# A change to a kernel

A Trainium2 kernel in raw Bass. Each change is traced through the code before it is run; then its result is given, and at the end why.

## The inputs

From the reference program:

~~~python
kernel_name = 'mk_vit_tower_cls_d2_tok_img768_r4_31c7b2'
~~~

The reference program's inputs, by name, type and shape:

~~~text
x: float32 [32, 3, 128, 128]
cls_tok: float32 [1, 1, 192]
L0_tok_a1_n1g: float32 [147]
L0_tok_a1_n1b: float32 [147]
L0_tok_a1_kqvw: float32 [147, 192]
L0_tok_a1_kqvb: float32 [192]
L0_tok_a1_projw: float32 [64, 64]
L0_tok_a1_projb: float32 [64]
L0_tok_a1_n2g: float32 [64]
L0_tok_a1_n2b: float32 [64]
L0_tok_a1_w1: float32 [64, 64]
L0_tok_a1_b1: float32 [64]
L0_tok_a1_w2: float32 [64, 64]
L0_tok_a1_b2: float32 [64]
L0_tok_a1_w: float32 [32, 64]
L0_tok_a2_n1g: float32 [576]
L0_tok_a2_n1b: float32 [576]
L0_tok_a2_kqvw: float32 [576, 192]
L0_tok_a2_kqvb: float32 [192]
L0_tok_a2_projw: float32 [64, 64]
L0_tok_a2_projb: float32 [64]
L0_tok_a2_n2g: float32 [64]
L0_tok_a2_n2b: float32 [64]
L0_tok_a2_w1: float32 [64, 64]
L0_tok_a2_b1: float32 [64]
L0_tok_a2_w2: float32 [64, 64]
L0_tok_a2_b2: float32 [64]
L0_tok_a2_w: float32 [32, 64]
L0_tok_proj_w: float32 [576, 192]
L0_tok_proj_b: float32 [192]
L0_attn_QW_w: float32 [192, 192]
L0_attn_QW_b: float32 [192]
L0_attn_KW_w: float32 [192, 192]
L0_attn_KW_b: float32 [192]
L0_attn_VW_w: float32 [192, 192]
L0_attn_VW_b: float32 [192]
L0_attn_OW_w: float32 [192, 192]
L0_attn_OW_b: float32 [192]
L0_ffn_ln1_g: float32 [192]
L0_ffn_ln1_b: float32 [192]
L0_ffn_qkv_w: float32 [576, 192]
L0_ffn_proj_w: float32 [192, 192]
L0_ffn_proj_b: float32 [192]
L0_ffn_ln2_g: float32 [192]
L0_ffn_ln2_b: float32 [192]
L0_ffn_gate_w: float32 [8, 192]
L0_ffn_gate_b: float32 [8]
L0_ffn_w1: float32 [8, 768, 192]
L0_ffn_b1: float32 [8, 768]
L0_ffn_w2: float32 [8, 192, 768]
L0_ffn_b2: float32 [8, 192]
L1_attn_A_w1: float32 [192, 384]
L1_attn_A_b1: float32 [384]
L1_attn_A_w2: float32 [384, 16]
L1_attn_A_b2: float32 [16]
L1_attn_B_w1: float32 [192, 384]
L1_attn_B_b1: float32 [384]
L1_attn_B_w2: float32 [384, 16]
L1_attn_B_b2: float32 [16]
L1_attn_C_w1: float32 [192, 384]
L1_attn_C_b1: float32 [384]
L1_attn_C_w2: float32 [384, 16]
L1_attn_C_b2: float32 [16]
L1_attn_d_w1: float32 [192, 192]
L1_attn_d_b1: float32 [192]
L1_attn_d_w2: float32 [192, 192]
L1_attn_d_b2: float32 [192]
L1_attn_D_param: float32 [192]
L1_attn_log_dt: float32 [192]
L1_ffn_Wg: float32 [8, 192]
L1_ffn_bg: float32 [8]
L1_ffn_W1: float32 [8, 469, 192]
L1_ffn_W2: float32 [8, 469, 192]
L1_ffn_W3: float32 [8, 192, 469]
~~~

## The kernel

This version passes the check below. Parts that the changes do not touch are left out, as marked.

~~~python
from contextlib import ExitStack
import concourse.bass as bass
from concourse import mybir
from concourse.alu_op_type import AluOpType as ALU
ACT = mybir.ActivationFunctionType
F32 = mybir.dt.float32
I32, U32 = mybir.dt.int32, mybir.dt.uint32
AX_X = mybir.AxisListType.X
PARTS = 128
BANK = 512
IMAGES, CHANNELS, SIDE = 32, 3, 128
EMB, FEATS = 64, 32
EPS = 1e-5
def dram(ap, offset, dims):
    return bass.AP(ap.tensor, offset, [list(d) for d in dims])
# ... lines 16 to 18 left out
def wait(eng, sem, n):
    if not isinstance(n, int) or n > 0:
        eng.wait_ge(sem, n)
class Stage:
    def __init__(self, nc, ctx, name):
        self.nc, self.ctx, self.name = nc, ctx, name
    def sbuf(self, name, shape, dtype=F32):
        return self.ctx.enter_context(self.nc.sbuf_tensor(f"{self.name}_{name}", shape, dtype))
    def psum(self):
        return self.ctx.enter_context(self.nc.psum_tensor(f"{self.name}_psum", [PARTS, 8 * BANK], F32))
    def sem(self, name):
        return self.nc.alloc_semaphore(name=f"{self.name}_{name}")
# ... lines 31 to 64 left out
def performer(nc, name, src, dst, w, first, image=None):
# ... lines 66 to 75 left out
    COLS = 256
    with ExitStack() as ctx:
        st = Stage(nc, ctx, name)
        ps = st.psum()
        ident = st.sbuf("ident", [PARTS, PARTS])
# ... lines 81 to 115 left out
        with ExitStack() as ctx2:
# ... lines 117 to 129 left out
            g2 = s2.sbuf("g2", [PARTS, 1])
# ... lines 131 to 137 left out
            pad = PaddedImage(nc, s2, image, src) if first else None
# ... lines 139 to 181 left out
            def _(act):
                if first:
                    pad.inside(act, s_sent)
                    pad.edges(act)
                    pad.arrived(act)
                act.wait_ge(s_ready, 1)
                for i in range(early):
                    load(act, i, i)
            @block.gpsimd
            def _(pool):
                make_identity(nc, pool, ident, s_id)
# ... lines 193 to 274 left out
        G = st.sbuf("G", [PARTS, tiles // 2, PARTS])
# ... lines 276 to 293 left out
        def live(i):
            return 0 <= i < steps if isinstance(i, int) else True
        def schedule(eng, body):
            for t in range(6):
                body(t, t % 2)
            with eng.Fori(6, steps, 2) as t:
                body(t, 0)
                body(t + 1, 1)
            for t in range(steps, steps + 4):
                body(t, t % 2)
        block = ctx.enter_context(nc.Block())
# ... lines 305 to 326 left out
            def body(t, p):
                if live(t) and not (isinstance(t, int) and t < early):
                    load(sp, t, p)
                if isinstance(t, int) and t == 1:
                    border()
                if live(t - 4):
                    store(t - 4, p)
# ... lines 334 to 467 left out
        def _(act):
            def body(t, p):
# ... lines 470 to 482 left out
                def squares(q):
# ... lines 484 to 492 left out
                    nc.scalar.copy(v1[:, tl, 0:EMB], KQ[q][:, :, 2 * EMB:3 * EMB]).then_inc(s["v"], 1)
                if live(m) and quads == 2:
                    squares(0)
                if live(k):
                    act.wait_ge(s["kv"], k + 1)
                    kv = KV.rearrange("p (i f) -> p i f", f=FEATS)
                    nc.scalar.copy(kvT[:].rearrange("p (i r) f -> p i r f", i=own), spread(kv, 2, 4 // own)).then_inc(s["kvs"], 1)
                if live(k):
                    act.wait_ge(s["qt"], k + 1)
                    nc.scalar.copy(RQ[:, 256:256 + PARTS * quads], bank(7)[:, 256:256 + PARTS * quads]).then_inc(s["rq"], 1)
                if live(l):
                    act.wait_ge(s["yt"], l + 1)
                    nc.scalar.copy(yT[:].rearrange("p t c -> p (t c)"), bank(7, half)).then_inc(s["yts"], 1)
                if live(l):
                    act.wait_ge(s["m1"], l + 1)
                    nc.scalar.activation(G[:].rearrange("p t c -> p (t c)"), bank(0, half), ACT.Gelu, bias=b1[:, 0:1]).then_inc(s["gelu"], 1)
# ... lines 509 to 512 left out
        def _(pe):
            def main_transposes(m):
# ... lines 515 to 517 left out
                for q in range(nt):
                    c0, rows = ktiles[0] if first else ktiles[q]
# ... lines 520 to 621 left out
def patches(nc, name, image, rows_c, dst, w):
    quads, tiles, steps = 2, 8, IMAGES
    KERN, MAIN, REM, SLOT = 147, 126, 21, 32
    COLS = 256
# ... lines 626 to 630 left out
    with ExitStack() as ctx:
        st = Stage(nc, ctx, name)
        ps = st.psum()
        ident = st.sbuf("ident", [PARTS, PARTS])
# ... lines 635 to 647 left out
        s = {n: st.sem(n) for n in names}
# ... lines 649 to 651 left out
        def copy(eng, i, p):
            eng.dma_start(dram(rows_c, i * IMG + 2 * LINE, [(SIDE, CHANNELS), (LINE, SIDE), (1, SIDE)]),
                          dram(image, i * (CHANNELS * SIDE * SIDE), [(SIDE * SIDE, CHANNELS), (SIDE, SIDE), (1, SIDE)])).then_inc(s["copied%d" % p], 16)
# ... lines 655 to 662 left out
        with ExitStack() as ctx2:
            s2 = Stage(nc, ctx2, name + "_prep")
            s_w, s_v, s_id, s_ready, s_small, s_clear, s_mask, s_raw, s_gain, s_mean, s_wide, s_kq, s_kqs, s_feat, s_wb, s_b1, s_row, s_gb, s_pad = (
                s2.sem(n) for n in ("w", "v", "id", "ready", "small", "clear", "mask", "raw", "gain", "mean", "wide", "kq", "kqs", "feat", "wb", "b1", "row", "gb", "pad"))
            gb = s2.sbuf("gb", [2, KERN])
# ... lines 668 to 683 left out
            g2 = s2.sbuf("g2", [PARTS, 1])
# ... lines 685 to 689 left out
            def _(sp):
                ctx2.enter_context(nc.allow_non_contiguous_dma(reason="columns of a few hundred gains and biases"))
                sp.wait_ge(s_wide, 1)
                for n, frm in enumerate(("n1g", "n1b")):
                    sp.dma_start(gb[n:n + 1, :], dram(w[frm], 0, [(1, 1), (1, KERN)])).then_inc(s_gb, 16)
# ... lines 695 to 716 left out
            def _(act):
                copy(act, 0, 0)
                act.wait_ge(s["edge"], 1)
                for end in (0, SIDE + 2):
                    act.dma_start(dram(rows_c, end * LINE, [(IMG, IMAGES), (1, 2 * LINE)]), zeros[:]).then_inc(s_pad, 16)
                copy(act, 1, 1)
                act.wait_ge(s_pad, 32)
                for i in range(EARLY):
                    act.wait_ge(s["edge"], i + 2)
                    load(act, i, i)
            @block.gpsimd
            def _(pool):
                make_identity(nc, pool, ident, s_id)
                nc.gpsimd.memset(w1[:], 0.0).then_inc(s_clear, 1)
                nc.gpsimd.memset(w2[:], 0.0).then_inc(s_clear, 1)
                nc.gpsimd.memset(projw1[:], 0.0).then_inc(s_clear, 1)
                nc.gpsimd.memset(pbcol[:], 0.0).then_inc(s_clear, 1)
                nc.gpsimd.memset(C64[:], 0.0).then_inc(s_mask, 1)
                pool.wait_ge(s_mask, 1)
                for b in range(2):
                    nc.gpsimd.memset(C64[EMB * b:EMB * b + EMB, EMB * b:EMB * b + EMB], -1.0 / EMB).then_inc(s_mask, 1)
            @block.vector
            def _(dve):
# ... lines 740 to 756 left out
                dve.wait_ge(s_gb, 16 * NG)
# ... lines 758 to 784 left out
                nc.vector.tensor_scalar(w1[:], w1[:], g2[:, 0:1], None, ALU.mult).then_inc(s_row, 1)
# ... lines 786 to 847 left out
        G = st.sbuf("G", [PARTS, tiles // 2, PARTS])
# ... lines 849 to 862 left out
        def live(i):
            return 0 <= i < steps if isinstance(i, int) else True
        def schedule(eng, body, end=steps):
            for t in range(6):
                body(t, t % 2)
            with eng.Fori(6, end, 2) as t:
                body(t, 0)
                body(t + 1, 1)
            for t in range(end, steps + 4):
                body(t, t % 2)
        block = ctx.enter_context(nc.Block())
# ... lines 874 to 887 left out
            def body(t, p):
                if live(t + 1) and not (isinstance(t, int) and t < EARLY - 1):
                    copy(sp, t + 1, 1 - p)
                if live(t) and not (isinstance(t, int) and t < EARLY):
                    load(sp, t, p)
                if isinstance(t, int) and t == 1:
                    border()
                if live(t - 4):
                    store(t - 4, p)
# ... lines 897 to 1006 left out
        def _(act):
            def body(t, p):
                m, k, l = t - 1, t - 2, t - 3
                if live(m):
                    act.wait_ge(s["trans"], 3 * m + 1)
                    nc.scalar.copy(RQ[:, 0:256], bank(3)[:, 0:256]).then_inc(s["rem"], 1)
                    for q in range(quads):
                        act.wait_ge(s["trans"], 3 * m + 2 + q)
                        nc.scalar.copy(hT[0:MAIN, q, :], ps[0:MAIN, q * BANK:(q + 1) * BANK]).then_inc(s["tback"], 1)
# ... lines 1016 to 1019 left out
                def squares(q):
# ... lines 1021 to 1028 left out
                    nc.scalar.copy(v1[1 - p][:, tl, 0:EMB], KQ[q][:, :, 2 * EMB:3 * EMB]).then_inc(s["v"], 1)
                if live(m):
                    squares(0)
                if live(k):
                    act.wait_ge(s["kv"], k + 1)
                    nc.scalar.copy(kvT[:], spread(KV, 1, 4)).then_inc(s["kvs"], 1)
                if live(k):
                    act.wait_ge(s["qt"], k + 1)
                    nc.scalar.copy(RQ[:, 256:256 + PARTS * quads], bank(7)[:, 256:256 + PARTS * quads]).then_inc(s["rq"], 1)
                if live(l):
                    act.wait_ge(s["yt"], l + 1)
                    nc.scalar.copy(yT[:].rearrange("p t c -> p (t c)"), bank(7, half)).then_inc(s["yts"], 1)
                if live(l):
                    act.wait_ge(s["m1"], l + 1)
                    nc.scalar.activation(G[:].rearrange("p t c -> p (t c)"), bank(0, half), ACT.Gelu, bias=b1[:, 0:1]).then_inc(s["gelu"], 1)
# ... lines 1044 to 1157 left out
DIM, SEQ, HALF = 192, 65, 96
TOKENS = IMAGES * SEQ
TILE, NTILE = 104, 20
def project(nc, src, dst, w, b, cls):
    steps, dim, taps = IMAGES // 2, 576, 9
    ktiles = [(128 * k, 128) for k in range(4)] + [(512, 65)]
    with ExitStack() as ctx:
        st = Stage(nc, ctx, "proj")
        ps = st.psum()
        ident = st.sbuf("ident", [PARTS, PARTS])
# ... lines 1168 to 1170 left out
        XT = st.sbuf("XT", [PARTS, 5, PARTS])
        O = [st.sbuf(f"O{p}", [PARTS, DIM]) for p in range(2)]
        s_w, s_id, s_ones, s_cls = st.sem("w"), st.sem("id"), st.sem("ones"), st.sem("cls")
        s_in = [st.sem(f"in{p}") for p in range(DEPTH)]
        s_out = [st.sem(f"out{p}") for p in range(2)]
        s_t, s_ts, s_t5, s_mm, s_o = st.sem("t"), st.sem("ts"), st.sem("t5"), st.sem("mm"), st.sem("o")
        block = ctx.enter_context(nc.Block())
# ... lines 1178 to 1202 left out
        def _(pool):
            make_identity(nc, pool, ident, s_id)
            for x in X:
                last = nc.gpsimd.memset(x[:, dim:], 1.0)
            last.then_inc(s_ones, 1)
        @block.tensor
        def _(pe):
            pe.wait_ge(s_id, 2)
            pe.wait_ge(s_ones, 1)
            for i in range(steps + 1):
                if i < steps:
# ... lines 1214 to 1216 left out
                    for k, (c0, rows) in enumerate(ktiles):
                        nc.tensor.transpose(ps[0:rows, PARTS * k:PARTS * k + PARTS], X[i % DEPTH][:, c0:c0 + rows], ident[:]).then_inc(s_t, 1)
# ... lines 1219 to 1229 left out
        def _(act):
            for i in range(steps):
                act.wait_ge(s_t, 5 * i + 4)
                nc.scalar.copy(XT[:, 0:4, :].rearrange("p k c -> p (k c)"), ps[:, 0:BANK]).then_inc(s_ts, 1)
        @block.vector
        def _(dve):
            for i in range(steps):
                dve.wait_ge(s_t, 5 * i + 5)
                nc.vector.tensor_copy(XT[0:EMB + 1, 4, :], ps[0:EMB + 1, BANK:BANK + PARTS]).then_inc(s_t5, 1)
                dve.wait_ge(s_mm, i + 1)
                wait(dve, s_out[i % 2], 16 * (i // 2))
                nc.vector.tensor_copy(O[i % 2][:], ps[:, (2 + i % 2) * BANK:(2 + i % 2) * BANK + DIM]).then_inc(s_o, 1)
# ... lines 1242 to 1253 left out
def attention(nc, name, src, raw, rows, known, stats, w, second):
    HG = 6
    with ExitStack() as ctx:
        st = Stage(nc, ctx, name)
        ident = st.sbuf("ident", [PARTS, PARTS])
# ... lines 1259 to 1266 left out
        with ExitStack() as ctx2:
# ... lines 1268 to 1275 left out
            s_w, s_mask, s_own, s_t, s_ts, s_b, s_c, s_g, s_qk, s_e, s_v, s_vs = (
                s2.sem(n) for n in ("w", "mask", "own", "t", "ts", "b", "c", "g", "qk", "e", "v", "vs"))
            COLS, NCH, WB = 416, 5, 4
# ... lines 1279 to 1318 left out
            def _(pe):
# ... lines 1320 to 1334 left out
                if second:
                    pe.wait_ge(s_g, 5)
# ... lines 1337 to 1357 left out
            def _(act):
# ... lines 1359 to 1362 left out
                if second:
                    act.wait_ge(s_t, 5)
                    for m in range(3):
                        nc.scalar.copy(WT[HALF:HALF + 1, 1, m, :], ps[HALF:HALF + 1, (WB + m) * BANK:(WB + m) * BANK + DIM]).then_inc(s_g, 1)
                    for kb in range(2):
                        nc.scalar.activation(WT[0:HALF, kb, 0:3, :], WT[0:HALF, kb, 0:3, :], ACT.Identity, scale=g[:, kb:kb + 1]).then_inc(s_g, 1)
# ... lines 1369 to 1374 left out
            def _(dve):
                if second:
                    nc.vector.memset(bpad[:], 0.0).then_inc(s_c, 1)
                nc.vector.memset(oT[HALF:HALF + 1, :, :], 1.0)
                dve.wait_ge(s_mask, 3)
                for e in range(2):
                    nc.vector.reduce_sum(own[:, e:e + 1], mask[:, e::2], axis=AX_X).then_inc(s_own, 1)
                norm.normalise(dve)
                for n, (mat, g_, c) in enumerate(jobs):
                    dve.wait_ge(s_qk, n + 1)
                    nc.vector.tensor_copy((qT, kT)[mat][:, g_, COLS * c:COLS * c + COLS], ps[0:HALF, (WB + n % 4) * BANK:(WB + n % 4) * BANK + COLS]).then_inc(s_e, 1)
        with ExitStack() as ctx2:
# ... lines 1387 to 1405 left out
            s = {n: s2.sem(n) for n in names}
# ... lines 1407 to 1412 left out
            def _(pool):
                for t in range(PAIRS + 2):
                    n, m = t - 1, t - 2
                    if 0 <= n < PAIRS:
                        pool.wait_ge(s["rs"], n + 1)
                        wait(pool, s["pt"], 3 * (n - 1))
                        nc.gpsimd.tensor_tensor(P[n % 2][:], E[n % 2][:], spread(rs[n % 2][:], 2, SEQ), ALU.mult).then_inc(s["p"], 1)
                    if 0 <= m < PAIRS:
                        pool.wait_ge(s["lT"], 1)
                        wait(pool, s["av"], m - 1)
                        nc.gpsimd.tensor_copy(pT[m % 2][:, :, :, MAIN], lateP[:, 2 * m * SLOTS:2 * (m + 1) * SLOTS].rearrange("p (n s) -> p s n", n=2)).then_inc(s["late"], 1)
# ... lines 1424 to 1461 left out
            def _(act):
                for t in range(PAIRS + 3):
# ... lines 1464 to 1473 left out
                    if t == 0:
                        act.wait_ge(s["lsc"], 1)
                        nc.scalar.copy(lateS[:], bL).then_inc(s["lcol"], 1)
# ... lines 1477 to 1479 left out
                    if t == 2:
                        act.wait_ge(s["lback"], 1)
                        nc.scalar.copy(lateP[:], bL).then_inc(s["lT"], 1)
# ... lines 1483 to 1537 left out
        with ExitStack() as ctx2:
            s2 = Stage(nc, ctx2, name + "_last")
            ps = s2.psum()
            s_pr, s_res = s2.sem("pr"), s2.sem("res")
            block = ctx2.enter_context(nc.Block())
            @block.tensor
            def _(pe):
                for i in range(NTILE):
                    wait(pe, s_res, i - 7)
                    for kb in range(2):
                        last = nc.tensor.matmul(ps[0:TILE, (i % 8) * BANK:(i % 8) * BANK + DIM], oT[0:HALF + kb, kb, TILE * i:TILE * i + TILE],
                                                WT[0:HALF + kb, kb, 3, :], start=(kb == 0), stop=(kb == 1))
                    last.then_inc(s_pr, 1)
            @block.vector
            def _(dve):
                for i in range(NTILE):
                    dve.wait_ge(s_pr, i + 1)
                    nc.vector.tensor_tensor(rows[:, i, :], ps[0:TILE, (i % 8) * BANK:(i % 8) * BANK + DIM], rows[:, i, :], ALU.add).then_inc(s_res, 1)
                    if i >= 1:
                        dve.wait_ge(s_res, i)
                        nc.vector.bn_stats(stats[:, i - 1, :], rows[:, i - 1, :])
                dve.wait_ge(s_res, NTILE)
                nc.vector.bn_stats(stats[:, NTILE - 1, :], rows[:, NTILE - 1, :])
STATE = 16
class NormedColumns:
# ... lines 1563 to 1565 left out
    def __init__(self, nc, st, ps, src, rows, xT, ident, xn, affine=None, raw=None, known=None):
        self.nc, self.ps, self.src, self.rows, self.xT, self.ident, self.xn = nc, ps, src, rows, xT, ident, xn
# ... lines 1568 to 1573 left out
        self.gb = st.sbuf("norm_gb", [HALF, 2, 2])
        self.loaded, self.gains, self.ident_done, self.consts, self.stat, self.moment, self.root, self.normed, self.in_psum, self.turned = (
            st.sem("norm_" + n) for n in ("loaded", "gains", "ident", "consts", "stat", "moment", "root", "normed", "in_psum", "turned"))
    def load(self, sp):
        if self.src is not None:
            sp.dma_start(self.rows[:], dram(self.src, 0, [(DIM, TILE), (TILE * DIM, NTILE), (1, DIM)])).then_inc(self.loaded, 16)
        if self.affine:
            with self.nc.allow_non_contiguous_dma(reason="columns of the norm's gain and bias"):
                for n in range(2):
                    for kb in range(2):
                        sp.dma_start(self.gb[:, n, kb:kb + 1], dram(self.affine[n], HALF * kb, [(1, HALF), (1, 1)])).then_inc(self.gains, 16)
# ... lines 1585 to 1612 left out
    def turn(self, pe, then=None):
# ... lines 1614 to 1626 left out
    def copy(self, act):
        if self.affine:
            act.wait_ge(self.gains, 64)
        for n in range(self.COPIES):
            g, kb = n // 2, n % 2
            act.wait_ge(self.in_psum, n + 1)
            out = self.xT[0:HALF, kb, self.PER * TILE * g:self.PER * TILE * (g + 1)]
            got = self.ps[0:HALF, (1 + n % self.BANKS) * BANK:(1 + n % self.BANKS) * BANK + self.PER * TILE]
            if self.affine:
                self.nc.scalar.activation(out, got, ACT.Identity, scale=self.gb[:, 0, kb:kb + 1], bias=self.gb[:, 1, kb:kb + 1]).then_inc(self.turned, 1)
            else:
                self.nc.scalar.copy(out, got).then_inc(self.turned, 1)
def state_space(nc, name, rows, known, stats, gains, bandc, w):
    GROUP = 4 * SEQ
# ... lines 1641 to 1643 left out
    COLS = IMAGES * SPAN
# ... lines 1645 to 1653 left out
    with ExitStack() as ctx:
        st = Stage(nc, ctx, name)
        ident = st.sbuf("ident", [PARTS, PARTS])
# ... lines 1657 to 1662 left out
        s_rep = st.sem("rep")
        with ExitStack() as ctx2:
            s2 = Stage(nc, ctx2, name + "_mlp")
            xT = s2.sbuf("xT", [HALF + 1, 2, TOKENS])
            W1 = s2.sbuf("W1", [HALF + 1, 2, 1344])
# ... lines 1668 to 1676 left out
            hid = [s2.sbuf(f"hid{p}", [PARTS, NL1, GROUP]) for p in range(2)]
            BC = s2.sbuf("BC", [32 + STATE, COLS])
            ratio = s2.sbuf("ratio", [HALF, 2, TOKENS])
            G = s2.sbuf("G", [HALF, 2, COLS])
# ... lines 1681 to 1683 left out
            s_w, s_l1, s_act, s_l2, s_e2, s_sc, s_dt, s_c, s_edge, s_one, s_dtr, s_sel, s_exp, s_cl, s_ln, s_gain, s_skip = (
                s2.sem(n) for n in ("w", "l1", "act", "l2", "e2", "sc", "dt", "c", "edge", "one", "dtr", "sel", "exp", "cl", "ln", "gain", "skip"))
# ... lines 1686 to 1689 left out
            def _(sp):
# ... lines 1691 to 1694 left out
                for m in "ABCd":
                    wide = DIM if m == "d" else 2 * DIM
                    sp.dma_start(W1[0:HALF, :, c:c + wide], dram(w[m + "_w1"], 0, [(wide, HALF), (HALF * wide, 2), (1, wide)])).then_inc(s_w, 16)
                    sp.dma_start(W1[HALF:HALF + 1, 1, c:c + wide], dram(w[m + "_b1"], 0, [(wide, 1), (1, wide)])).then_inc(s_w, 16)
# ... lines 1699 to 1718 left out
                for kb in range(2):
                    sp.wait_ge(s_gain, kb + 1)
                    sp.dma_start(dram(gains, kb * HALF * COLS, [(COLS, HALF), (1, COLS)]), G[:, kb, :]).then_inc(s_sc, 16)
                sp.wait_ge(s_sc, 64)
            @block.gpsimd
            def _(pool):
# ... lines 1725 to 1732 left out
                nc.gpsimd.memset(G[:].rearrange("p k (i c) -> p k i c", c=SPAN)[:, :, :, 0:1], 0.0).then_inc(s_edge, 1)
# ... lines 1734 to 1765 left out
            def l1(ft):
                return (PARTS * ft, PARTS) if ft < 9 else (9 * PARTS + HALF * (ft - 9), HALF)
            @block.tensor
            def _(pe):
# ... lines 1770 to 1773 left out
                def layer2(g):
                    pe.wait_ge(s_act, NL1 * (g + 1))
                    wait(pe, s_e2, NB2 * g)
                    for k in range(3):
                        for i, (_, slot, ft) in enumerate(slots):
                            last = nc.tensor.matmul(ps[32 * slot:32 * slot + STATE, 4 * BANK:4 * BANK + GROUP], W2[:, i, k, :], hid[g % 2][:, ft + k, :],
                                                    start=(k == 0), stop=(k == 2))
                            if k == 2:
                                last.then_inc(s_l2, 1)
                    for mb in range(2):
# ... lines 1784 to 1786 left out
                        last.then_inc(s_l2, 1)
                for g in range(groups):
                    for ft in range(NL1):
                        c0, rows_ = l1(ft)
# ... lines 1791 to 1796 left out
                        last.then_inc(s_l1, 1)
# ... lines 1798 to 1801 left out
            def _(act):
# ... lines 1803 to 1807 left out
                def evacuate2(g):
                    act.wait_ge(s_l2, NL2 * g + 3)
# ... lines 1810 to 1819 left out
                    for mb in range(2):
                        act.wait_ge(s_l2, NL2 * g + 4 + mb)
                        nc.scalar.activation(ratio[:, mb, GROUP * g:GROUP * (g + 1)], ps[0:HALF, (5 + mb) * BANK:(5 + mb) * BANK + GROUP], ACT.Identity,
                                             bias=b2d[:, mb:mb + 1]).then_inc(s_e2, 1)
                for g in range(groups):
                    for ft in range(NL1):
                        _, rows_ = l1(ft)
                        n = NL1 * g + ft
                        act.wait_ge(s_l1, n + 1)
                        if g >= 2 and ft == 0:
                            act.wait_ge(s_l2, NL2 * (g - 1))
                        nc.scalar.activation(hid[g % 2][0:rows_, ft, :], ps[0:rows_, (n % 4) * BANK:(n % 4) * BANK + GROUP],
                                             ACT.Silu).then_inc(s_act, 1)
# ... lines 1833 to 1841 left out
        with ExitStack() as ctx2:
# ... lines 1843 to 1849 left out
            s_gr = [s2.sem(f"gr{p}") for p in range(NEWEST)]
            s_e, s_coef, s_x, s_scan, s_prod, s_acc, s_ev, s_lay, s_ld = (
                s2.sem(n) for n in ("e", "coef", "x", "scan", "prod", "acc", "ev", "lay", "ld"))
# ... lines 1853 to 1877 left out
            def _(pool):
                pool.wait_ge(s_rep, 32)
                for n in range(UNITS):
                    _, _, cols = unit(n)
                    pool.wait_ge(s_scan, n + 1)
                    wait(pool, s_acc, n - 1)
                    nc.gpsimd.tensor_tensor(prod[n % 2][:], S[n % 2][:], crep[:, cols], ALU.mult).then_inc(s_prod, 1)
# ... lines 1885 to 1901 left out
            def _(act):
                def evacuate(e):
                    act.wait_ge(s_acc, 4 * (e + 1))
                    nc.scalar.copy(yS[:, e, :].rearrange("p (i c) -> p i c", c=SEQ), tokens(Y[e % 2])).then_inc(s_ev, 1)
                for n in range(UNITS):
                    act.wait_ge(s_e, n + 1)
                    nc.scalar.activation(E[n % 2], E[n % 2], ACT.Exp).then_inc(s_coef, 1)
                    if n % 4 == 2 and n >= 6:
                        evacuate((n - 6) // 4)
                evacuate(UNITS // 4 - 1)
# ... lines 1912 to 1933 left out
        with ExitStack() as ctx2:
            s2 = Stage(nc, ctx2, name + "_last")
            ps = s2.psum()
            s_t, s_res = s2.sem("t"), s2.sem("res")
            block = ctx2.enter_context(nc.Block())
            @block.tensor
            def _(pe):
                for i in range(NTILE):
                    wait(pe, s_res, i - 7)
                    for kb in range(2):
                        c = (i % 8) * BANK + HALF * kb
                        last = nc.tensor.transpose(ps[0:TILE, c:c + HALF], yT[:, kb, TILE * i:TILE * i + TILE], ident[0:HALF, 0:HALF])
                    last.then_inc(s_t, 1)
            @block.vector
            def _(dve):
                for i in range(NTILE):
                    dve.wait_ge(s_t, i + 1)
                    nc.vector.tensor_tensor(rows[:, i, :], ps[0:TILE, (i % 8) * BANK:(i % 8) * BANK + DIM], rows[:, i, :], ALU.add).then_inc(s_res, 1)
                    if i >= 1:
                        dve.wait_ge(s_res, i)
                        nc.vector.bn_stats(stats[:, i - 1, :], rows[:, i - 1, :])
                dve.wait_ge(s_res, NTILE)
                nc.vector.bn_stats(stats[:, NTILE - 1, :], rows[:, NTILE - 1, :])
EXPERTS = 8
def experts(nc, name, rows, base, h_out, known, stats, xs, ys, w, gated):
    slots = 1 if gated else 2
    ntiles = (slots * TOKENS + PARTS - 1) // PARTS + EXPERTS - 1
    ntiles += ntiles % 2
    hidden = 469 if gated else 768
# ... lines 1963 to 1969 stand in the diff
        st = Stage(nc, ctx, name)
        source = st.sbuf("source", [PARTS, ntiles], U32)
        target = st.sbuf("target", [PARTS, ntiles], U32)
        score = [st.sbuf(f"score{k}", [TILE, NTILE]) for k in range(slots)]
        texp = st.sbuf("texp", [1, ntiles], I32)
        ident = st.sbuf("ident", [PARTS, PARTS])
        W1 = st.sbuf("W1", [HALF + 1, 2, EXPERTS, 2 * cut])
        W2 = st.sbuf("W2", [PARTS, nft, EXPERTS, DIM])
        B2 = None if gated else st.sbuf("B2", [PARTS, EXPERTS, DIM])
        with ExitStack() as ctx2:
# ... lines 1980 to 1983 left out
            norm = NormedColumns(nc, s2, ps, None, rows, xT, ident, xn, None if gated else (w["lng"], w["lnb"]), known=known)
            zeros = s2.sbuf("zeros", [1, XW])
            graw = s2.sbuf("graw", [EXPERTS, DIM + 1])
            GT = s2.sbuf("GT", [HALF + 1, 2, EXPERTS])
# ... lines 1988 to 2020 left out
            s_g, s_keep, s_zero, s_gt, s_gts, s_lg, s_cst, s_v, s_oh, s_rank, s_slot, s_exp, s_inv, s_up = (
                s2.sem(n) for n in ("g", "keep", "zero", "gt", "gts", "lg", "cst", "v", "oh", "rank", "slot", "exp", "inv", "up"))
            parts1 = 2 if gated else 1
            raw1 = [s2.sbuf(f"raw1{p}", [PARTS, parts1, nft, DIM]) for p in range(2)]
            raw2 = [s2.sbuf(f"raw2{p}", [HALF, 2, hidden]) for p in range(2)]
            s_in = [s2.sem(f"in{p}") for p in range(2)]
            s_b, s_t, s_e, s_gate = s2.sem("b"), s2.sem("t"), s2.sem("e"), s2.sem("gate")
            whole = hidden // PARTS
            left = hidden - whole * PARTS
            jobs = []
            for part in range(parts1):
                for kb in range(2):
                    for f0 in range(0, nft, 4):
                        jobs.append((1, part, kb, fts[f0:f0 + 4]))
            for f0, (c0, k) in enumerate(fts):
                jobs.append((2, f0, 0, [(c0, k)]))
# ... lines 2037 to 2052 left out
            def _(sp):
                norm.load(sp)
                with nc.allow_non_contiguous_dma(reason="eight biases"):
                    sp.dma_start(graw[:, 0:DIM], w["gate_w"]).then_inc(s_g, 16)
                    sp.dma_start(graw[:, DIM:], dram(w["gate_b"], 0, [(1, EXPERTS), (1, 1)])).then_inc(s_g, 16)
                def body(e, p):
                    wait(sp, s_t, njobs * (e - 1))
                    sp.sem_inc(s_gate, 1)
                    for part in range(parts1):
                        frm = w["w1"][part]
                        sp.dma_start(raw1[p][:, part, 0:whole, :], dram(frm, e * (hidden * DIM), [(DIM, PARTS), (PARTS * DIM, whole), (1, DIM)])).then_inc(s_in[p], 16)
                        if left:
                            sp.dma_start(raw1[p][0:left, part, whole, :], dram(frm, e * (hidden * DIM) + whole * PARTS * DIM, [(DIM, left), (1, DIM)])).then_inc(s_in[p], 16)
                    sp.dma_start(raw2[p][:], dram(w["w2"], e * (hidden * DIM), [(hidden, HALF), (HALF * hidden, 2), (1, hidden)])).then_inc(s_in[p], 16)
                first_experts(body)
                if not gated:
                    sp.dma_start(W1[HALF:HALF + 1, 1, :, :].rearrange("p e c -> p (e c)"), dram(w["b1"], 0, [(EXPERTS * hidden, 1), (1, EXPERTS * hidden)])).then_inc(s_b, 16)
# ... lines 2070 to 2074 left out
                if gated:
                    sp.dma_start(dram(xs, XW + DIM, [(XW, TILE), (TILE * XW, NTILE), (1, DIM)]), rows[:]).then_inc(s_keep, 16)
                other_experts(sp, body)
                if not gated:
                    sp.wait_ge(s_b, 32)
                sp.wait_ge(s_keep, 48 if gated else 32)
# ... lines 2081 to 2099 left out
            def _(pe):
                def body(e, p):
                    pe.wait_ge(s_in[p], 16 * ndma * (e - p + 2) // 2 if isinstance(e, int) else (e - p) * (8 * ndma) + 16 * ndma)
                    for n, (kind, a, kb, ts) in enumerate(jobs):
                        wait(pe, s_e, njobs * e + n - (nbanks - 1))
                        b = (3 + n % nbanks) * BANK
                        if kind == 1:
                            for f, (c0, k) in enumerate(ts):
                                last = nc.tensor.transpose(ps[0:HALF, b + PARTS * f:b + PARTS * f + k],
                                                           raw1[p][0:k, a, c0 // PARTS, HALF * kb:HALF * kb + HALF], ident[0:k, 0:k])
                        else:
                            c0, k = ts[0]
# ... lines 2112 to 2115 left out
                pe.wait_ge(s_g, 32)
# ... lines 2117 to 2119 left out
                last.then_inc(s_gt, 1)
                first_experts(body)
                pe.wait_ge(s_gts, 1)
                def logits(g):
                    pe.wait_ge(norm.turned, 2 * (g + 1))
                    for i in range(norm.PER * g, norm.PER * (g + 1)):
                        for kb in range(2):
                            last = nc.tensor.matmul(ps[0:TILE, 2 * EXPERTS + EXPERTS * i:2 * EXPERTS + EXPERTS * i + EXPERTS],
                                                    xT[0:HALF + kb, kb, TILE * i:TILE * i + TILE], GT[0:HALF + kb, kb, :], start=(kb == 0), stop=(kb == 1))
                    last.then_inc(s_lg, 1)
                norm.turn(pe, logits)
# ... lines 2131 to 2145 left out
            def _(dve):
# ... lines 2147 to 2151 left out
                dve.wait_ge(s_gt, 1)
                nc.vector.tensor_copy(GT[0:HALF, 0, :], ps[0:HALF, 0:EXPERTS])
                nc.vector.tensor_copy(GT[:, 1, :], ps[0:HALF + 1, EXPERTS:2 * EXPERTS]).then_inc(s_gts, 1)
# ... lines 2155 to 2213 left out
                if gated:
# ... lines 2215 to 2227 left out
            def _(act):
                def body(e, p):
                    for n, (kind, a, kb, ts) in enumerate(jobs):
                        act.wait_ge(s_t, njobs * e + n + 1)
                        b = (3 + n % nbanks) * BANK
                        if kind == 1:
                            c0 = a * hidden + ts[0][0]
                            k = sum(x[1] for x in ts)
                            to = W1[0:HALF, kb, bass.ds(e, 1), c0:c0 + k].rearrange("p a c -> p (a c)")
                            nc.scalar.copy(to, ps[0:HALF, b:b + k]).then_inc(s_e, 1)
                        else:
                            k = ts[0][1]
                            to = W2[0:k, a, bass.ds(e, 1), :].rearrange("p a c -> p (a c)")
                            nc.scalar.copy(to, ps[0:k, b:b + DIM]).then_inc(s_e, 1)
                first_experts(body)
                norm.copy(act)
                other_experts(act, body)
                if slots == 2:
                    act.wait_ge(s_rank, 1)
                    act.wait_ge(s_oh, 1)
                    act.wait_ge(s_slot, 1)
                    nc.scalar.activation(score[1][:], score[1][:], ACT.Exp).then_inc(s_exp, 1)
        with ExitStack() as ctx2:
            s2 = Stage(nc, ctx2, name + "_tiles")
            ps = s2.psum()
            RING = 4
# ... lines 2254 to 2277 stand in the diff
            def made(p):
                return ps[:, (5 + p) * BANK:(5 + p) * BANK + DIM]
            def live(i):
                return 0 <= i < ntiles if isinstance(i, int) else True
            def schedule(eng, body):
                for t in range(RING):
                    body(t, t)
                with eng.Fori(RING, ntiles - RING + 1, RING) as t:
                    for n in range(RING):
                        body(t + n, n)
                for t in range(ntiles, ntiles + 2):
                    body(t, t % RING)
            def landed(t, n):
                return 16 * (t // RING + 1) if isinstance(t, int) else (t - n) * (16 // RING) + 16
# ... lines 2292 to 2312 stand in the diff
                    if t < ntiles:
                        wait(pool, s_y if gated else s_xt, t - RING + 1)
                        nc.gpsimd.indirect_dma_start(out=X[t % RING][:], out_offset=None, in_=dram(xs, 0, [(XW, TOKENS + 1), (1, XW)]),
                                                     in_offset=bass.IndirectOffsetOnAxis(ap=source[:, t:t + 1], axis=0)).then_inc(s_in[t % RING], 16)
                def scatter(t):
                    pool.wait_ge(s_y, t + 1)
                    wait(pool, s_out[(t - 1) % 2], 16 * ((t + 1) // 2))
                    if gated:
                        nc.gpsimd.indirect_dma_start(out=h_out, out_offset=bass.IndirectOffsetOnAxis(ap=target[:, t:t + 1], axis=0),
                                                     in_=Y[t % 2][:], in_offset=None, bounds_check=TOKENS - 1, oob_is_err=False).then_inc(s_out[t % 2], 16)
                    else:
                        nc.gpsimd.indirect_dma_start(out=dram(ys, 0, [(DIM, ROWS + TOKENS + 1), (1, DIM)]),
                                                     out_offset=bass.IndirectOffsetOnAxis(ap=target[:, t:t + 1], axis=0),
                                                     in_=Y[t % 2][:], in_offset=None).then_inc(s_out[t % 2], 16)
                for t in range(RING - 1):
                    gather(t)
                for t in range(ntiles):
                    gather(t + RING - 1)
                    scatter(t)
                for p in range(2):
                    pool.wait_ge(s_out[p], 16 * ntiles // 2)
            @block.tensor
            def _(pe):
                def turn(t, n):
                    pe.wait_ge(s_in[n], landed(t, n))
                    wait(pe, s_xts, t)
                    for kb in range(2):
                        last = nc.tensor.transpose(turned(kb), X[n][:, HALF * kb:HALF * kb + HALF], ident[:])
# ... lines 2341 to 2350 stand in the diff
                                                start=(f == 0), stop=(f == nft - 1))
                    last.then_inc(s_l2, 1)
                def body_direct(t, n):
                    p = n % 2
                    m, k = t - 1, t - 2
                    if live(t):
# ... lines 2357 to 2399 stand in the diff
                    act.wait_ge(s_gb, 64)
                def body_direct(t, n):
# ... lines 2402 to 2428 stand in the diff
                def columns(t, p):
                    dve.wait_ge(s_xt, t + 1)
                    wait(dve, s_l1, 2 * (t - 1))
                    for kb in range(2):
                        if gated:
                            last = nc.vector.tensor_copy(XT[p][0:HALF, kb, :], turned(kb))
                        else:
                            last = nc.vector.tensor_scalar(XT[p][0:HALF, kb, :], turned(kb), gb[:, 0, kb:kb + 1], gb[:, 1, kb:kb + 1], ALU.mult, ALU.add)
                    last.then_inc(s_xts, 1)
                def finish(k, n):
                    p = n % 2
                    if not gated:
                        e = expert(dve, k)
                    dve.wait_ge(s_l2, k + 1)
                    if not isinstance(k, int) or k >= 2:
                        dve.wait_ge(s_out[p], 16 * (k // 2) if isinstance(k, int) else (k - p) * 8)
                    if gated:
                        nc.vector.tensor_tensor(Y[p][:], made(p), X[n][:, DIM:2 * DIM], ALU.add).then_inc(s_y, 1)
                    else:
                        nc.vector.tensor_tensor(Y[p][:], made(p), B2[:, bass.ds(e, 1), :].rearrange("p a c -> p (a c)"), ALU.add).then_inc(s_y, 1)
                def body(t, n):
                    p = n % 2
# ... lines 2451 to 2472 stand in the diff
        with ExitStack() as ctx2:
            s2 = Stage(nc, ctx2, name + "_sum")
            Yg = [s2.sbuf(f"Y{k}", [TILE, NTILE, DIM]) for k in range(slots)]
            PIECES = 5
            per = NTILE // PIECES
            s_ga = [[s2.sem(f"ga{k}{i}") for i in range(PIECES)] for k in range(slots)]
            s_v = s2.sem("v")
            block = ctx2.enter_context(nc.Block())
            @block.sync
            def _(sp):
                for q in range(PIECES):
                    for k in range(slots):
                        sp.dma_start(Yg[k][:, per * q:per * q + per, :],
                                     dram(ys, (ROWS * k + 1 + TILE * per * q) * DIM, [(DIM, TILE), (TILE * DIM, per), (1, DIM)])).then_inc(s_ga[k][q], 16)
            @block.vector
            def _(dve):
                n = 0
                for q in range(PIECES):
                    for k in range(slots):
                        dve.wait_ge(s_ga[k][q], 16)
                        wait(dve, s_v, n)
                        for i in range(per * q, per * q + per):
                            nc.vector.scalar_tensor_tensor(rows[:, i, :], Yg[k][:, i, :], score[k][:, i:i + 1], rows[:, i, :], ALU.mult, ALU.add).then_inc(s_v, 1)
                            n += 1
                    dve.wait_ge(s_v, n)
                    for i in range(per * q, per * q + per):
                        nc.vector.bn_stats(stats[:, i, :], rows[:, i, :])
def tower(nc, a, out):
# ... lines 2501 to 2515 left out
    second = {"w": {c: (a["L0_ffn_qkv_w"], DIM * i) for i, c in enumerate("qkv")}, "b": {"o": a["L0_ffn_proj_b"]},
              "lng": a["L0_ffn_ln1_g"], "lnb": a["L0_ffn_ln1_b"]}
    second["w"]["o"] = (a["L0_ffn_proj_w"], 0)
# ... lines 2519 to 2527 left out
    with nc.sbuf_tensor("stats_a", [TILE, NTILE, 6], F32) as stats_a, nc.sbuf_tensor("stats_b", [TILE, NTILE, 6], F32) as stats_b, \
            nc.sbuf_tensor("h_b", [TILE, NTILE, DIM], F32) as h_b:
        with nc.sbuf_tensor("h_a", [TILE, NTILE, DIM], F32) as h_a:
            with nc.cleanup_on_exit():
                attention(nc, "at", h0, None, h_a, None, stats_a, first, False)
            with nc.cleanup_on_exit():
                attention(nc, "fa", None, h_a, h_b, stats_a, stats_b, second, True)
# ... lines 2535 to 2550 left out
~~~

## The check

Each version is built for the chip and then run in the instruction-level simulator with its race detector on. The run must end, and the outputs must be finite and agree with the reference within bounds. A version can fail by a data race, a semaphore race, a deadlock, NaN or inf, wrong values, a read of memory that it has not written, or a refusal by the build. The simulator fills memory that was never written with NaN and refuses most reads of bytes that still belong to an earlier tile. The race detector takes semaphore waits and drains, with what follows from them, as order. Queue order serves between TensorE's matmuls and transposes, except in the row-tile case below; on another engine it does not order a compute instruction's write after an earlier compute instruction's read, whatever the distance. It also counts as data races, when nothing orders them, two engines on one PSUM bank and 32-partition quadrant, reads included; two matmuls from different row tiles of one tiling mode into one bank and quadrant; and two Pool instructions in which different Q7 cores both read or both write the same 16 partitions, the cores being counted from each operand's start partition. A wait on an engine's compute instruction covers its earlier compute instructions. Most reads of SBUF or PSUM bytes last written under another tensor's name are refused, padding included.

## Change 1, to the kernel above

~~~diff
--- before.py
+++ after.py
@@ -1963,7 +1963,6 @@
     fts = [(c, min(PARTS, hidden - c)) for c in range(0, hidden, PARTS)]
     nft = len(fts)
     cut = hidden if gated else 384
-    direct = not gated
     ROWS = 4096
     XW = 2 * DIM if gated else DIM
     with ExitStack() as ctx:
@@ -2254,24 +2253,17 @@
             X = [s2.sbuf(f"X{p}", [PARTS, XW]) for p in range(RING)]
             XT = [s2.sbuf(f"XT{p}", [HALF + 1, 2, PARTS]) for p in range(2)]
             GT = [s2.sbuf(f"GT{p}", [PARTS, nft, PARTS]) for p in range(2)]
-            mine = [s2.sbuf(f"mine{p}", [HALF + 1, 2, hidden]) for p in range(RING)] if direct else None
-            G = None if direct else s2.sbuf("G", [PARTS, hidden])
-            act_out = s2.sbuf("act_out", [PARTS, hidden]) if gated else G
+            mine = [s2.sbuf(f"mine{p}", [HALF + 1, 2, cut + PARTS * nft]) for p in range(RING)]
+            act_out = s2.sbuf("act_out", [PARTS, nft, PARTS]) if gated else None
             Y = [s2.sbuf(f"Y{p}", [PARTS, DIM]) for p in range(2)]
             gb = s2.sbuf("gb", [HALF, 2, 2])
             s_in = [s2.sem(f"in{p}") for p in range(RING)]
             s_mine = [s2.sem(f"mine{p}") for p in range(RING)]
             s_out = [s2.sem(f"out{p}") for p in range(2)]
-            s_gb, s_xt, s_xts, s_l1, s_g1, s_g2, s_gt, s_gts, s_l2, s_y = (
-                s2.sem(n) for n in ("gb", "xt", "xts", "l1", "g1", "g2", "gt", "gts", "l2", "y"))
-            s_g = s_g2 if gated else s_g1
-            gper = 1 if gated else 2
+            s_gb, s_pad, s_xt, s_xts, s_l1, s_g1, s_g2, s_l2, s_y = (
+                s2.sem(n) for n in ("gb", "pad", "xt", "xts", "l1", "g1", "g2", "l2", "y"))
             def turned(kb):
                 return ps[0:HALF, PARTS * kb:PARTS * kb + PARTS]
-            def across(f, n):
-                return ps[:, BANK + PARTS * f:BANK + PARTS * (f + n)]
-            def hid(c):
-                return ps[:, (3 + c) * BANK:(3 + c) * BANK + cut]
             def hidT(p, f, n):
                 c = (1 + 2 * p) * BANK + PARTS * f
                 return ps[:, c:c + PARTS * n]
@@ -2292,21 +2284,22 @@
             def expert(eng, i):
                 return eng.value_load(texp[0:1, i:i + 1] if isinstance(i, int) else texp[0:1, bass.ds(i, 1)], min_val=0, max_val=EXPERTS - 1)
             block = ctx2.enter_context(nc.Block())
-            if not gated:
-                @block.sync
-                def _(sp):
+            ncopy = 1 if gated else 2
+            @block.sync
+            def _(sp):
+                if not gated:
                     with nc.allow_non_contiguous_dma(reason="columns of the norm's gain and bias"):
                         for n, m in enumerate(("lng", "lnb")):
                             for kb in range(2):
                                 sp.dma_start(gb[:, n, kb:kb + 1], dram(w[m], HALF * kb, [(1, HALF), (1, 1)])).then_inc(s_gb, 16)
-                    def body(t, n):
-                        if live(t):
-                            wait(sp, s_l1, 2 * (t - RING + 1))
-                            e = expert(sp, t)
-                            sp.dma_start(mine[n][0:HALF, :, :], W1[0:HALF, :, bass.ds(e, 1), :].rearrange("p k a c -> p k (a c)")).then_inc(s_mine[n], 16)
-                            sp.dma_start(mine[n][HALF:HALF + 1, 1, :], W1[HALF:HALF + 1, 1, bass.ds(e, 1), :].rearrange("p a c -> p (a c)")).then_inc(s_mine[n], 16)
-                    if direct:
-                        schedule(sp, body)
+                def body(t, n):
+                    if live(t):
+                        wait(sp, s_l1, 2 * (t - RING + 1))
+                        e = expert(sp, t)
+                        sp.dma_start(mine[n][0:HALF, :, 0:2 * cut], W1[0:HALF, :, bass.ds(e, 1), :].rearrange("p k a c -> p k (a c)")).then_inc(s_mine[n], 16)
+                        if not gated:
+                            sp.dma_start(mine[n][HALF:HALF + 1, 1, 0:2 * cut], W1[HALF:HALF + 1, 1, bass.ds(e, 1), :].rearrange("p a c -> p (a c)")).then_inc(s_mine[n], 16)
+                schedule(sp, body)
             @block.gpsimd
             def _(pool):
                 def gather(t):
@@ -2341,10 +2334,10 @@
                     last.then_inc(s_xt, 1)
                 def second(k, p):
                     e = expert(pe, k)
-                    if direct:
+                    if gated:
+                        pe.wait_ge(s_g2, k + 1)
+                    else:
                         pe.wait_ge(s_g1, 2 * k + 2)
-                    else:
-                        pe.wait_ge(s_gts, 2 * k + 2)
                     wait(pe, s_y, k - 1)
                     for f, (c0, w_) in enumerate(fts):
                         last = nc.tensor.matmul(made(p), GT[p][0:w_, f, :], W2[0:w_, f, bass.ds(e, 1), :].rearrange("p a c -> p (a c)"),
@@ -2357,43 +2350,25 @@
                         turn(t, n)
                     if live(m):
                         q = (n - 1) % RING
-                        pe.wait_ge(s_mine[q], 2 * landed(m, q))
+                        pe.wait_ge(s_mine[q], ncopy * landed(m, q))
                         pe.wait_ge(s_xts, m + 1)
-                        wait(pe, s_g1, 2 * (m - 1))
-                        for f in range(nft):
+                        if gated:
+                            wait(pe, s_g2, m - 1)
+                        else:
+                            wait(pe, s_g1, 2 * (m - 1))
+                        for f in range(2 * nft if gated else nft):
+                            c = (f // nft) * cut + PARTS * (f % nft)
                             for kb in range(2):
-                                last = nc.tensor.matmul(hidT(1 - p, f, 1), mine[q][0:HALF + kb, kb, PARTS * f:PARTS * f + PARTS],
-                                                        XT[1 - p][0:HALF + kb, kb, :], start=(kb == 0), stop=(kb == 1))
-                            if f in (3, nft - 1):
+                                k = HALF if gated else HALF + kb
+                                last = nc.tensor.matmul(hidT(1 - p, f, 1), mine[q][0:k, kb, c:c + PARTS],
+                                                        XT[1 - p][0:k, kb, :], start=(kb == 0), stop=(kb == 1))
+                            if f == 3 or f == (2 * nft if gated else nft) - 1:
                                 last.then_inc(s_l1, 1)
                     if live(k):
                         second(k, p)
-                def body_turned(t, n):
-                    p = n % 2
-                    m = t - 1
-                    if live(t):
-                        turn(t, n)
-                    if live(m):
-                        pe.wait_ge(s_g, gper * t)
-                        wait(pe, s_gts, 2 * m)
-                        for f, (c0, k) in enumerate(fts):
-                            last = nc.tensor.transpose(ps[0:k, BANK + PARTS * f:BANK + PARTS * f + PARTS], G[:, c0:c0 + k], ident[:])
-                        last.then_inc(s_gt, 1)
-                    if live(t):
-                        e = expert(pe, t)
-                        pe.wait_ge(s_xts, t + 1)
-                        wait(pe, s_g1, t if gated else 2 * t)
-                        if gated:
-                            wait(pe, s_g2, t)
-                        for c in range(2):
-                            for kb in range(2):
-                                k = HALF if kb == 0 or gated else HALF + 1
-                                last = nc.tensor.matmul(hid(c), XT[p][0:k, kb, :], W1[0:k, kb, bass.ds(e, 1), cut * c:cut * c + cut].rearrange("p a c -> p (a c)"),
-                                                        start=(kb == 0), stop=(kb == 1))
-                            last.then_inc(s_l1, 1)
-                    if live(m):
-                        second(m, 1 - p)
-                schedule(pe, body_direct if direct else body_turned)
+                if gated:
+                    pe.wait_ge(s_pad, RING)
+                schedule(pe, body_direct)
             @block.scalar
             def _(act):
                 if not gated:
@@ -2402,27 +2377,22 @@
                     p = n % 2
                     m = t - 1
                     if live(m):
+                        if gated:
+                            act.wait_ge(s_l1, 2 * m + 1)
+                            wait(act, s_g2, m)
+                            nc.scalar.activation(act_out[:].rearrange("p f c -> p (f c)"), hidT(1 - p, 0, nft), ACT.Silu).then_inc(s_g1, 1)
+                            return
                         wait(act, s_l2, m - 1)
                         for c, (f, w_) in enumerate(((0, 4), (4, nft - 4))):
                             act.wait_ge(s_l1, 2 * m + c + 1)
                             nc.scalar.activation(GT[1 - p][:, f:f + w_, :].rearrange("p f c -> p (f c)"), hidT(1 - p, f, w_), ACT.Gelu).then_inc(s_g1, 1)
-                def body_turned(t, n):
-                    p = n % 2
-                    m = t - 1
-                    if live(m) and nft > 4:
-                        act.wait_ge(s_gt, t)
-                        wait(act, s_l2, m - 1)
-                        nc.scalar.copy(GT[1 - p][:, 4:, :].rearrange("p f c -> p (f c)"), across(4, nft - 4)).then_inc(s_gts, 1)
-                    if live(t):
-                        for c in range(1 if gated else 2):
-                            act.wait_ge(s_l1, 2 * t + c + 1)
-                            if c == 0:
-                                wait(act, s_g2 if gated else s_gt, t)
-                            nc.scalar.activation(act_out[:, cut * c:cut * c + cut], hid(c), ACT.Silu if gated else ACT.Gelu).then_inc(s_g1, 1)
-                schedule(act, body_direct if direct else body_turned)
+                schedule(act, body_direct)
             @block.vector
             def _(dve):
-                if not gated:
+                if gated:
+                    for p in range(RING):
+                        nc.vector.memset(mine[p][:, :, 2 * cut:], 0.0).then_inc(s_pad, 1)
+                else:
                     for p in range(2):
                         nc.vector.memset(XT[p][HALF:HALF + 1, :, :], 1.0)
                     dve.wait_ge(s_gb, 64)
@@ -2451,22 +2421,14 @@
                     m, k = t - 1, t - 2
                     if live(t):
                         columns(t, p)
-                    if live(m) and not direct:
-                        dve.wait_ge(s_gt, t)
+                    if live(m) and gated:
+                        dve.wait_ge(s_l1, 2 * m + 2)
+                        dve.wait_ge(s_g1, m + 1)
                         wait(dve, s_l2, m - 1)
-                        if gated:
-                            nc.vector.tensor_copy(GT[1 - p][:, 0:3, :].rearrange("p f c -> p (f c)"), across(0, 3)).then_inc(s_gts, 1)
-                            w_ = fts[3][1]
-                            nc.vector.tensor_copy(GT[1 - p][0:w_, 3, :], ps[0:w_, BANK + 3 * PARTS:BANK + 4 * PARTS]).then_inc(s_gts, 1)
-                        else:
-                            nc.vector.tensor_copy(GT[1 - p][:, 0:4, :].rearrange("p f c -> p (f c)"), across(0, 4)).then_inc(s_gts, 1)
+                        nc.vector.tensor_tensor(GT[1 - p][:].rearrange("p f c -> p (f c)"), act_out[:].rearrange("p f c -> p (f c)"),
+                                                hidT(1 - p, nft, nft), ALU.mult).then_inc(s_g2, 1)
                     if live(k):
                         finish(k, (n - 2) % RING)
-                    if live(t) and gated:
-                        dve.wait_ge(s_l1, 2 * t + 2)
-                        dve.wait_ge(s_g1, t + 1)
-                        wait(dve, s_gt, t)
-                        nc.vector.tensor_tensor(G[:], act_out[:], hid(1), ALU.mult).then_inc(s_g2, 1)
                 schedule(dve, body)
         if gated:
             return
~~~

### Trace

1. The diff in order:
   - `direct` goes.
   - `mine` becomes `[97, 2, cut + 128*nft]` for both kinds. `act_out` becomes `[128, nft, 128]` for gated. `G`, `across`, `hid`, `s_gt`, `s_gts` go and `s_pad` is new.
   - The sync block now runs for gated too, with `ncopy` DMAs per tile.
   - PE `second` waits on `s_g2` or `s_g1`. PE `body_direct` serves both kinds, with a loop over `2*nft` groups for gated and a new name `k` for the row count. `body_turned` goes, and a wait on `s_pad` comes.
   - ACT gets a gated Silu branch.
   - DVE gets pad memsets and a product into `GT`.

2. Shapes. Gated: hidden = cut = 469, nft = 4, with `fts` widths 128, 128, 128, 85, and `mine` width 469+512 = 981. Ungated: hidden 768, cut 384, nft 6, width 1152. Does ungated run out of SBUF? `mine` is 4·2·1152·4 = 36864 B, W1 49152, W2 36864, B2 6144, X+XT+GT+Y about 12.8 KB, and the row and stats tensors about 31 KB. That is near 175 KB against about 208 KiB, so it fits with wide room.

3. Columns read by gated matmuls: `c = (f // nft) * cut + PARTS * (f % nft)` gives 0,128,256,384,469,597,725,853. The last ends at 981. The DMA fills 0:938 and `memset(mine[p][:, :, 2 * cut:], 0.0)` fills 938:981, counted by `s_pad` to 4. PE has `wait_ge(s_pad, RING)`. Columns 469..511 read by f=3 are finite weights. The surplus rows 85..127 are never contracted, because `second` uses `GT[p][0:w_, f, :]`. No NaN arises here. The memset and DMA bytes are disjoint.

4. Banks. `hidT(p, f, n)` starts at bank 1+2p. Gated f=0..3 fills bank 1 (or 3), and f=4..7 fills bank 2 (or 4). `s_l1` steps after f=3 and f=7. ACT reads the first bank after `2*m+1` while PE writes the second. DVE reads the second after `2*m+2`. These are different banks, which the Trainium skill's PSUM page allows at the same time. DVE's product has one PSUM input, which is legal.

5. Reuse. Is `act_out`, a single buffer, overwritten early? ACT waits `s_g2 >= m`, so product m-1 has read it. PE rewrites the banks of tile m after `s_g2 >= m-1`, so product m-2 is done, and that product waited on Silu m-2 through `s_g1`. `GT` is guarded by `wait(dve, s_l2, m - 1)`. These waits are sound so long as `s_l2` is really incremented per tile.

6. Mine ring. SP waits `s_l1 >= 2*(t-3)`, so tile t-4 has been read. PE waits `ncopy * landed(m, q)`: gated m=0 gives 16, m=4 gives 32; ungated gives 32, 64. In the loop at n=0, q=3 and m-q = t-4, so the count agrees. This closes.

7. Who increments `s_l2`? Only `second(k, p)`, by `last.then_inc(s_l2, 1)`. It is called in `body_direct` under `if live(k): second(k, p)`, after the group loop. The question is what `k` holds there. The top line is `m, k = t - 1, t - 2`. The new line inside the loop is `k = HALF if gated else HALF + kb`, a plain assignment in the same function, which rebinds `k`. After the loop `k` is 96 for gated, and 97 for ungated (kb = 1).

8. PE by hand, either kind.
   - t=0: m=-1 is not live, k=-2, no second.
   - t=1: m=0 is live, the loop sets k=96 or 97, and `live` tests `0 <= 96 < 24` (gated: ceil(2080/128)=17, +7=24) or `0 <= 97 < 40` (ungated: 33+7=40). Both are False.
   - t=2: tile 0 should go through `second(0, 0)`. The loop for m=1 has run, so k is 96 or 97 again and `second` is not emitted.
   - Fori body: t is a register expression, but k is the Python int 96 or 97, so `live` takes its int branch and is False. `second` is absent from every looped trip too.
   - t=ntiles: m=ntiles-1 is live, so k is overwritten again. No second.
   - t=ntiles+1: m=ntiles is not live, so k=ntiles-1 survives and one `second` is emitted. `s_l2` can reach at most 1, at the very end of the PE stream.

9. DVE by hand. t=0: `columns(0)`. t=1: `columns(1)`, gated product 0. t=2: `columns(2)`, gated product 1, then `finish(0, 0)`, with `dve.wait_ge(s_l2, k + 1)`, that is `s_l2 >= 1`. DVE's own `k` is not rebound, so this wait exists. It can be met only by PE's last instruction group.

10. Can PE get there? At t=3, `turn(3)` needs `s_xts >= 3`, given by `columns(2)`. At t=4, `turn(4)` needs `s_xts >= 4`, given by `columns(3)`, which stands behind DVE's stuck `finish(0)`. PE stops in `turn(4)` at latest; for t=3 with m=2, it needs `s_g2 >= 1` or `s_g1 >= 2` and `s_xts >= 3`, all available. Thus DVE waits for PE and PE waits for DVE. Pool also stops, in `scatter(0)` on `s_y >= 1`. Nothing else increments `s_l2` or `s_xts`.

11. Could a race or NaN come first? PE writes to bank 0 and the hidden banks are ordered by waits as in steps 4 and 5. Missing `second` calls remove accesses and add none, and DVE never reads the unwritten `made` bank, since its wait is not met. The ungated path has the same rebinding, so whichever experts stage runs first stops.

12. Weighing: layout, padding, banks and counts close. The rebound `k` in PE's `body_direct` drops `second` for nearly every tile, certain on every schedule. The forecast is a standstill between `finish(0)` on DVE and `turn(4)` on PE.

Verdict before the run: it deadlocks (chance of passing: 2 in 100).

### Result

The version deadlocked.

~~~text
DeadlockException: Deadlock detected!
simulate(): machine quiescent with 5 timeline(s) still parked — deadlock:
  Core 0: PE waits for PL, PL waits for DVE, DVE waits for PE.
  The program has branches, so an instruction said to be still to come may never run.
  Core 0: PE is stuck at I-10502 (EventSemaphore, just before kernel.py:2333): moe_tiles_in0 (Sem130) is 16 and must be >= 32. PL I-10094 (DMACopy, kernel.py:2308) would add 16, but comes 3 instructions after I-10089, where PL is stuck; 8 more instructions would add to it.
  Core 0: PL is stuck at I-10089 (RegisterMove, just before kernel.py:2317): moe_tiles_y (Sem148) is 0 and must be >= 1. DVE I-10780 (TensorTensor, kernel.py:2418) would add 1, but comes 1 instruction after I-15339, where DVE is stuck; 7 more instructions would add to it.
  Core 0: DVE is stuck at I-15339 (FusedRegOps, just before kernel.py:2418): moe_tiles_l2 (Sem147) is 0 and must be >= 1. PE I-10674 (Matmult, kernel.py:2343) would add 1, but comes 100 instructions after I-10502, where PE is stuck.
  Core 0: SP is stuck at I-15318 (FusedRegOps, just before kernel.py:2285): moe_tiles_l1 (Sem144) is 6 and must be >= 8. PE I-10527 (Matmult, kernel.py:2363) would add 1, but comes 13 instructions after I-10502, where PE is stuck; 9 more instructions would add to it.
  Core 0: ACT is stuck at I-10687 (EventSemaphore, just before kernel.py:2388): moe_tiles_l2 (Sem147) is 0 and must be >= 1. PE I-10674 (Matmult, kernel.py:2343) would add 1, but comes 100 instructions after I-10502, where PE is stuck.
~~~

## Trying a fix

Steps 7 to 10 found this: `k = HALF if gated else HALF + kb` rebinds PE's tile index, so `second` is dropped and moe_tiles_l2 stays 0 where DVE needs 1. PE stops in `turn(4)`, on moe_tiles_in0 at 16 of 32. A separate name for the row count restores `second`.

~~~diff
--- before.py
+++ after.py
@@ -2360,7 +2360,7 @@
                             c = (f // nft) * cut + PARTS * (f % nft)
                             for kb in range(2):
-                                k = HALF if gated else HALF + kb
-                                last = nc.tensor.matmul(hidT(1 - p, f, 1), mine[q][0:k, kb, c:c + PARTS],
-                                                        XT[1 - p][0:k, kb, :], start=(kb == 0), stop=(kb == 1))
+                                depth = HALF if gated else HALF + kb
+                                last = nc.tensor.matmul(hidT(1 - p, f, 1), mine[q][0:depth, kb, c:c + PARTS],
+                                                        XT[1 - p][0:depth, kb, :], start=(kb == 0), stop=(kb == 1))
                             if f == 3 or f == (2 * nft if gated else nft) - 1:
                                 last.then_inc(s_l1, 1)
~~~

With `k` left at `t - 2`, PE emits `second` once per tile, `s_l2` rises by one each time, and `finish(k)` releases `s_y`, the scatter and the next gather. The patch adds no wait, buffer or access beyond those the change meant. The remaining risk is the gated stage, which was never reached: its pad, banks and counts close when recounted for 24 tiles. A pass is expected. Chance of passing: 92 in 100.

The patched version passed the check.

The pass confirms that the renamed row count restores `second` for each tile and that the gated stage, which the first run did not reach, also satisfies the check; the patched version was not run on a chip. The patch cures the fault. It adds no order and gives up nothing of the change. Renaming the tile index in `m, k = t - 1, t - 2` and its uses would serve as well.

## Why change 1 failed

The rule is Python's name binding while the kernel is built, read from the code: an assignment in a nested loop rebinds the name for the rest of the function. Before the change, `body_direct` wrote `HALF + kb` in the slices themselves, and `body_turned`, which did assign `k`, called `second(m, 1 - p)`. The failing program lacks every increment of `s_l2` but the one at the end of PE's stream, so a chip would hang as well (not run).

The trace in hindsight. The forecast of a deadlock was right, and steps 7 and 8 decided it. The message supports them with its one remaining PE increment of `moe_tiles_l2`.

Step 10 is false in "DVE waits for PE and PE waits for DVE". In `turn(4)` the wait on `s_in[0]` comes first. Its data comes from `gather(4)`, which stands behind Pool's `scatter(0)`, so PE waits for Pool, Pool for DVE and DVE for PE. The wait `s_xts >= 4` stands later and was not reached. Step 12 repeats the two-engine cycle.

Step 11 left open which stage stops first. ACT's wait on `moe_tiles_l2` shows that it is the ungated one, since the gated branch of ACT has no such wait. The patched version's pass bears out the trace's finding that layout, padding, banks and counts close.

To carry over. When a change adds an assignment inside a loop of a kernel-building function, check whether a later guard or call in that function still reads the name, and count how often the guarded instruction and its semaphore increment are then emitted.
